# A change to a kernel

A Trainium2 kernel in raw Bass. Each change is traced through the code before it is run; then its result is given, and at the end why.

## The inputs

From the reference program:

~~~python
kernel_name = 'mk_flamingo_gated_d4_seqx_r8_c239d5'
~~~

The reference program's inputs, by name, type and shape:

~~~text
x: float32 [4, 256, 256]
ctx_1024: float32 [4, 256, 128]
fside_BxS2xS2_0: float32 [4, 256, 256]
g_xattn: float32 [4]
g_ffn: float32 [4]
L0_xattn_in_proj_w: float32 [256, 128]
L0_xattn_conv_w: float32 [256, 4]
L0_xattn_conv_b: float32 [256]
L0_xattn_x_proj_w: float32 [40, 256]
L0_xattn_dt_proj_w: float32 [256, 8]
L0_xattn_dt_proj_b: float32 [256]
L0_xattn_A_log: float32 [256, 16]
L0_xattn_D: float32 [256]
L0_ffn_Wr: float32 [8, 256]
L0_ffn_Wg: float32 [8, 176, 256]
L0_ffn_Wu: float32 [8, 176, 256]
L0_ffn_Wd: float32 [8, 256, 176]
L0_ffn_Wsg: float32 [352, 256]
L0_ffn_Wsu: float32 [352, 256]
L0_ffn_Wsd: float32 [256, 352]
L1_ffn_W_up: float32 [1024, 256]
L1_ffn_W_gate: float32 [1024, 256]
L1_ffn_W_down: float32 [256, 1024]
L2_xattn_Wq: float32 [256, 2048]
L2_xattn_Wk: float32 [128, 2048]
L2_xattn_Wv: float32 [128, 2048]
L2_xattn_Wo: float32 [2048, 256]
L2_xattn_gq: float32 [128]
L2_xattn_gk: float32 [128]
L2_ffn_w_gate: float32 [1024, 256]
L2_ffn_w_up: float32 [1024, 256]
L2_ffn_w_down: float32 [256, 1024]
L2_ffn_ln_weight: float32 [1024]
L3_xattn_Wq: float32 [128, 128]
L3_xattn_bq: float32 [128]
L3_xattn_Wk: float32 [128, 128]
L3_xattn_bk: float32 [128]
L3_ffn_w_gate_up: float32 [2048, 256]
L3_ffn_w_proj: float32 [256, 1024]
~~~

## The kernel

This version passes the check below. Parts that the changes do not touch are left out, as marked.

~~~python
from contextlib import ExitStack
import numpy as np
import concourse.bass as bass
from concourse import mybir
F32 = mybir.dt.float32
F32R = mybir.dt.float32r
BF16 = mybir.dt.bfloat16
U32 = mybir.dt.uint32
ALU = mybir.AluOpType
ACT = mybir.ActivationFunctionType
AXX = mybir.AxisListType.X
P = 128
B, S, D = 4, 256, 256
C = 128
NST = 16
DTR = 8
NE, FE, FS = 8, 176, 352
FR = NE * FE
FA = FR + FS
NC1 = (FA + P - 1) // P
NCR = FR // P
F = 1024
NCF = F // P
NH = 16
# ... lines 25 to 37 left out
    def sig(self, key, *label):
        s = self.sem(key)
        seen, n = self.seen[key], self.place[key]
        if label in seen:
            n %= len(seen)
            assert seen[n] == label, (key, label)
        else:
            assert n == len(seen), (key, label)
            seen.append(label)
        self.place[key] = n + 1
        return s, 1
    def at(self, b, key, *label):
        s = self.sem(key)
        if self.known is None:
            return s, 0
        n = self.known[key].index(label) + 1
        if b is None:
            return s, n
        b, ahead = b if isinstance(b, tuple) else (b, 0)
        return s, b * len(self.known[key]) + (ahead * len(self.known[key]) + n)
# ... lines 58 to 60 left out
def interleave(*stages):
    place = {s: next(s) for s in stages}
    while place:
        s = min(place, key=lambda s: place[s])
        at0 = place.pop(s)
        for new in s:
            assert new >= at0
            place[s] = new
            break
def build(nc, a, out, known=None):
    ctx = ExitStack()
    with ctx:
        o = Order(nc, ctx, known)
        sig, at = o.sig, o.at
# ... lines 75 to 85 left out
        identb = sb("identb", [P, P], BF16)
# ... lines 87 to 89 left out
        early = sb("early", [P, FR])
        esel = early[0:72, 0:FR // 2].bitcast(BF16)
        x4, e0 = cut(early, 0, 2, D)
        hT4, e0 = cut(early, e0, 2, S)
        cxT4, e0 = cut(early, e0, S)
        ln_ahead4 = []
        for dims in ((2, 6), (2, 2), (2,), (2,)):
            buf, e0 = cut(early, e0, *dims)
            ln_ahead4.append(buf)
        iota8 = sb("iota8", [P, NE])
# ... lines 100 to 109 left out
        wr = sb("wr", [P, 2, NE])
        first = sb("first", [P, 2 * FA * 2 + NC1 * D])
        wg1, e0 = cut(first, 0, 2, FA)
        wu1, e0 = cut(first, e0, 2, FA)
        wd1, e0 = cut(first, e0, NC1, D)
        wq4, e0 = cut(first, 0, 2, NH * P)
        wk4, e0 = cut(first, e0, NH, P)
        lnw, e0 = cut(first, e0, F)
        kT_tail, e0 = cut(first, e0, 6, S)
        pm_extra, e0 = cut(first, e0, 2, S)
        dg_extra, e0 = cut(first, e0, 2, P)
# ... lines 121 to 139 left out
        fw, e0 = cut(fside, 0, 2, D)
        fwT, e0 = cut(fside, e0, 2, D)
# ... lines 142 to 151 left out
        ssm_u, e0 = cut(sarena, 0, 3, 512)
        sdu, e0 = cut(sarena, e0, 2, S)
        sy, e0 = cut(sarena, e0, 2, S)
        ssm_da = sb("ssm_da", [P, 2, 2, S])
        m4f = m4[:, :, :].rearrange("p a b -> p (a b)")
        sdl, e0 = cut(m4f, 0, 2, S)
        su, e0 = cut(m4f, e0, 2, S)
        zs, e0 = cut(m4f, e0, 2, D)
        cxT0, e0 = cut(m4f, e0, S)
        s_a, e0 = cut(m4f, e0, 2 * S)
        s_b, e0 = cut(m4f, e0, 2 * S)
        s_c, e0 = cut(m4f, e0, 2 * S)
        lnst0, e0 = cut(m4f, e0, 2, 6)
        lnmv0, e0 = cut(m4f, e0, 2, 2)
        lnv0, e0 = cut(m4f, e0, 2)
        lnr0, e0 = cut(m4f, e0, 2)
# ... lines 168 to 181 left out
        lg = sb("lg", [P, 2, NE])
# ... lines 183 to 185 left out
        w1a = sb("w1a", [P, 2, NE])
        w1b = sb("w1b", [P, 2, NE])
# ... lines 188 to 190 left out
        dg2, e0 = cut(arena, 0, 4, P)
        xs2, e0 = cut(arena, e0, 4, D)
        rr2, e0 = cut(arena, e0, 4, D)
        hh2, e0 = cut(arena, e0, 2, D)
        a2a, e0 = cut(arena, e0, 2, P)
        a2, e0 = cut(arena, e0, 2, P)
# ... lines 197 to 203 left out
        qT, e0 = cut(pool0, 0, NH, S)
        kT_head, e0 = cut(pool0, e0, 10, S)
# ... lines 206 to 275 left out
        AT0 = {"in": 1, "ln": 1, "conv": 3, "gate": 3, "silu": 7, "proj": 9, "dt": 11, "plus": 13, "delta": 16}
# ... lines 277 to 299 left out
            def phase_a(b, last):
                one = slice(B - 1, B) if last else bass.ds(b, 1)
                for dst, src in ((cx[:, :, :], "cx"), (cxT[:, :], "cxT"), (fw, "fw"), (fwT, "fwT")):
                    sp.dma_start(flat(dst), a[src][one, :, :].rearrange("o p f -> p (o f)")).then_inc(dma_sem("loadA"), 16)
                if not last:
                    sp.wait_ge(*at(b, "sx.dve", "x", 1))
                    load_ahead(bass.ds(b + 1, 1))
                else:
                    sp.wait_ge(*at(b, "sx.dve", "yg"))
                    for n, src in enumerate(STAGED7):
                        if n:
                            sp.wait_ge(*at(None, "prep.act", "wb", n - 1))
                        sp.dma_start(stage7, a[src]).then_inc(dma_sem("staged7"), 16)
                    sp.wait_ge(*at(None, "prep.act", "wb", 2))
                    sp.wait_ge(*at(b, "s1.pe", "dn", NC1 - 1))
                    sp.dma_start(wq4, a["wq4"].rearrange("p (a b) -> p a b", a=2)).then_inc(dma_sem("w4"), 16)
                    sp.dma_start(wk4, a["wk4"].rearrange("p (a b) -> p a b", a=NH)).then_inc(dma_sem("w4"), 16)
                    sp.dma_start(lnw, a["lnw"]).then_inc(dma_sem("w4"), 16)
                    load_x4(slice(0, 1))
                    sp.wait_ge(*at(b, "s2.dve", "x", 1))
                    load_cx(slice(0, 1))
                    sp.dma_start(wvT, a["wvT"]).then_inc(dma_sem("wvo"), 16)
                    sp.dma_start(wo, a["wo"]).then_inc(dma_sem("wvo"), 16)
                sp.wait_ge(*at(b, "s3.dve", "x", 1))
                sp.dma_start(out[one, :, :].rearrange("o p f -> p (o f)"), flat(xo[:, :, :])).then_inc(dma_sem("storeA"), 16)
                sp.wait_ge(dma_sem("storeA"), b * 16 + 16)
                sp.sem_inc(pace)
            with sp.Fori(0, B - 1) as b:
                phase_a(b, False)
            phase_a(B - 1, True)
            def phase_b(b, last):
                one = slice(B - 1, B) if last else bass.ds(b, 1)
                for dst, src in ((x[:, :, :], out), (cxT[:, :], a["cxT"])):
                    sp.dma_start(flat(dst), src[one, :, :].rearrange("o p f -> p (o f)")).then_inc(dma_sem("loadB"), 16)
                if not last:
                    sp.wait_ge(*at(b, "s4.pe", "kq", NH - 1))
                    load_x4(bass.ds(b + 1, 1))
                    sp.wait_ge(*at(b, "sa.pe", "o", NH - 1))
                    load_cx(bass.ds(b + 1, 1))
                sp.wait_ge(*at(b, "s7.dve", "x", 1))
                sp.dma_start(out[one, :, :].rearrange("o p f -> p (o f)"), flat(xo[:, :, :])).then_inc(dma_sem("storeB"), 16)
                sp.wait_ge(dma_sem("storeB"), b * 16 + 16)
                sp.sem_inc(pace)
            with sp.Fori(0, B - 1) as b:
                phase_b(b, False)
            phase_b(B - 1, True)
            sp.wait_ge(dma_sem("storeB"), 16 * B)
        @block.gpsimd
        def _(pool):
            g = nc.gpsimd
            K = "prep.pool"
            g.memset(mhalf[:, :], -0.5).then_inc(*sig(K, "mh"))
            g.memset(ident[:, :], 0.0).then_inc(*sig(K, "z"))
            g.memset(sel[:, :, :], 0.0).then_inc(*sig(K, "z2"))
            g.memset(ones[:, :], 1.0).then_inc(*sig(K, "ones"))
            g.memset(early[:, :], 0.0).then_inc(*sig(K, "z30"))
            g.memset(w3[:, :, :], 0.0).then_inc(*sig(K, "z31"))
            g.memset(blockmean[:, :], 1.0 / 64).then_inc(*sig(K, "z4"))
            g.memset(phalf[:, :], 0.5).then_inc(*sig(K, "ph"))
            g.memset(eps5[:, :], 1e-5).then_inc(*sig(K, "e5"))
            g.memset(hot[:, :], 0.0).then_inc(*sig(K, "hot0"))
            pool.wait_ge(*at(None, K, "hot0"))
            for i in range(3):
                g.memset(hot[:, 15 + 32 * i:16 + 32 * i], 1.0).then_inc(*sig(K, "hot", i))
            g.memset(xpad[:, :, 0:3], 0.0).then_inc(*sig(K, "xpad"))
            g.memset(ssm_da[:, :, :, 0:1], 0.0).then_inc(*sig(K, "da0"))
            pool.wait_ge(*at(None, K, "da0"))
            g.affine_select(out=ident[:, :], in_=ident[:, :], compare_op=ALU.not_equal, fill=1.0, base=0,
                            pattern=[[-1, P]], channel_multiplier=1).then_inc(*sig(K, "ident"))
            for i in range(3):
                g.affine_select(out=sel[:, :, :], in_=sel[:, :, :], compare_op=ALU.not_equal, fill=1.0,
                                base=-32 * i, pattern=[[-1, NST], [0, P]], channel_multiplier=1
                                ).then_inc(*sig(K, "sel", i))
                pool.wait_ge(*at(None, K, "sel", i))
            lo, hi = blockmean[:, 0:64], blockmean[:, 64:P]
            g.affine_select(out=lo, in_=lo, compare_op=ALU.is_ge, fill=0.0, base=63, pattern=[[0, 64]],
                            channel_multiplier=-1).then_inc(*sig(K, "b0"))
            g.affine_select(out=hi, in_=hi, compare_op=ALU.is_ge, fill=0.0, base=-64, pattern=[[0, 64]],
                            channel_multiplier=1).then_inc(*sig(K, "b1"))
            g.iota(iota8[:, :], [[1, NE]], base=0, channel_multiplier=0,
# ... lines 380 to 396 stand in the diff
                g.tensor_tensor(lnr, lnv, mhalf[:, 0:2], ALU.pow).then_inc(*sig(f"{k}.pool", "lnr"))
            def s0(b):
                yield AT0["ln"]
                ln(b, "s0")
                yield AT0["plus"]
                pool.wait_ge(*at(b, "s0.act", "e1"))
                pool.wait_ge(*at(b, "s0.dve", "g"))
                pool.sem_inc(pace)
                g.tensor_scalar(s_wm, s_e1, 1.0, None, ALU.add).then_inc(*sig("s0.pool", "wm"))
                pool.wait_ge(*at(b, "s0.pool", "wm"))
                pool.wait_ge(*at(b, "s0.dve", "lo"))
                pool.sem_inc(pace)
                g.tensor_scalar(s_w1, s_wm, 1.0, None, ALU.subtract).then_inc(*sig("s0.pool", "w1"))
                yield AT0["plus"] + 1
                pool.wait_ge(*at(b, "s0.pool", "w1"))
                g.tensor_tensor(s_w1, s_e1, s_w1, ALU.subtract).then_inc(*sig("s0.pool", "lost"))
                yield AT0["delta"]
                pool.sem_inc(pace)
                for e in range(2):
                    g.tensor_scalar(sy[:, e, :], su[:, e, :], evec[:, e, 6:7], None, ALU.mult).then_inc(*sig("s0.pool", "yd", e))
                pool.wait_ge(*at(b, "s0.pool", "yd", 1))
                for n in range(NST):
                    yield at_state(n) + 1
                    pool.wait_ge(*at(b, "s0.dve", "hc", n))
                    if n:
                        pool.wait_ge(*at(b, "s0.pool", "y", n - 1))
                    g.tensor_tensor(sy, sy, ssm_u[:, n % 3, :].rearrange("p (e t) -> p e t", e=2), ALU.add).then_inc(*sig("s0.pool", "y", n))
            def s1(b):
                yield AT1["ln"]
                ln(b, "s1")
                for p, c in enumerate(ORDER1):
                    if c < NCR:
                        yield at_chunk(p) + 1
                        pool.wait_ge(*at(b, "s1.dve", "t2", p))
                        pool.wait_ge(*at(b, "r1.act", "wbe", c // 2))
                        if p >= 3:
                            pool.wait_ge(*at(b, "s1.pe", "dn", p - 3))
                        g.tensor_tensor(ac[p % 3][:, :], quarter(t2, p), wb[:, c, :], ALU.mult).then_inc(*sig("s1.pool", "act", p))
            def s2(b):
                yield AT2(0, 0)
                ln(b, "s2")
                for i in range(2):
                    n = 2 - i
                    yield AT2(i, 3)
                    pool.wait_ge(*at(b, "s2.dve", "ratio", i))
                    g.tensor_tensor(v2[:, i, 4:4 + n], v2[:, i, 2:2 + n], phalf[:, 0:n], ALU.pow).then_inc(*sig("s2.pool", "s", i))
            def swiglu(b, k):
                yield AT7["ln"]
                ln(b, k)
                for c in range(NCF):
                    yield at7(c) + 2
                    pool.wait_ge(*at(b, f"{k}.act", "hi", c))
                    if c >= 3:
                        pool.wait_ge(*at(b, f"{k}.pe", "dn", c - 3))
                    g.tensor_tensor(acl[c % 3][:, :], quarter(t2, c), ach[c % 3][:, :].bitcast(F32), ALU.subtract).then_inc(*sig(f"{k}.pool", "lo", c))
                    if k == "s7":
                        pool.wait_ge(*at(b, "s7.act", "sq", c))
                        if c:
                            pool.wait_ge(*at(b, "s7.pool", "ss", c - 1))
                            g.tensor_tensor(ss7[:, :], ss7[:, :], sq4[c % 2], ALU.add).then_inc(*sig("s7.pool", "ss", c))
                        else:
                            pool.sem_inc(pace)
                            g.tensor_copy(ss7[:, :], sq4[0]).then_inc(*sig("s7.pool", "ss", c))
                if k == "s7":
                    yield AT7["end"]
                    pool.wait_ge(*at(b, "s7.dve", "ms"))
                    g.tensor_tensor(s7v[:, 2:4], s7v[:, 0:2], mhalf[:, 0:2], ALU.pow).then_inc(*sig("s7.pool", "r"))
            def s4(b):
                yield AT4["ln"]
                ln(b, "s4")
            def s5(b):
                yield AT5["ln"]
                ln(b, "s5")
                for t in range(2):
                    for f in range(4):
                        c = 4 * t + f
                        yield at5h(c) + 2.6
                        pool.wait_ge(*at(b, "s5.act", "sq", c))
                        part = hs5[t][:, f * S:f * S + S]
                        g.tensor_tensor(part, part, lnw[:, f * S:f * S + S], ALU.mult).then_inc(*sig("s5.pool", "v", c))
                        if f == 0 and t:
                            yield AT5["tail0"] + 1
                            rsqrt5(b, 0)
                yield AT5["tail1"] + 1
                rsqrt5(b, 1)
            def rsqrt5(b, t):
                pool.wait_ge(*at(b, "s5.dve", "ms", t))
                g.tensor_tensor(v5[:, 20 + t:21 + t], v5[:, 18 + t:19 + t], mhalf[:, 0:1], ALU.pow).then_inc(*sig("s5.pool", "r", t))
            def s6(b):
                yield AT6["ln"]
                ln(b, "s6")
            def front(b):
                yield from s1(b)
                yield from s2(b)
                yield from later(swiglu(b, "s3"), A3)
# ... lines 492 to 498 stand in the diff
            pool.wait_ge(dma_sem("w4"), 48)
            def phase_b(b, ahead):
                interleave(rest(b), *([s4((b, 1))] if ahead else []))
                pool.wait_ge(*at(b, "s7.dve", "x", 1))
            def rest(b):
                yield from s5(b)
                yield from s6(b)
                yield from swiglu(b, "s7")
            interleave(s4(0))
            with pool.Fori(0, B - 1) as b:
                phase_b(b, True)
            phase_b(B - 1, False)
        @block.scalar
        def _(act):
            s = nc.scalar
            K = "prep.act"
            act.wait_ge(dma_sem("w0"), NW0)
            s.activation(tg[:, :], gates[:, :], ACT.Tanh).then_inc(*sig(K, "tg"))
            s.activation(nega[:, :, :], evec[:, :, 7:23], ACT.Exp).then_inc(*sig(K, "a"))
            act.wait_ge(*at(None, K, "a"))
            s.activation(nega[:, :, :], nega[:, :, :], ACT.Copy, scale=-1.0).then_inc(*sig(K, "nega"))
            s.activation(tgh[:, :], tg[:, :], ACT.Copy, scale=0.5).then_inc(*sig(K, "tgh"))
            s.activation(hcw[:, :, :], evec[:, :, 0:5], ACT.Copy, scale=0.5).then_inc(*sig(K, "hcw"))
            def ternary():
                for n in range(6):
                    yield at_ternary(n)
                    act.wait_ge(dma_sem(f"staged{n % 2}"), 16 * (n // 2 + 1))
                    if n:
                        act.wait_ge(*at(None, K, "abs", n - 1))
                    s.activation(q7b[2][:, :], stage_slot[n % 2], ACT.Abs, accum_out=wsum[:, n:n + 1]).then_inc(*sig(K, "abs", n))
            def group_ternary():
                for n in range(3):
                    yield at_group(n, -2)
                    act.wait_ge(dma_sem("staged7"), 16 * (n + 1))
                    s.activation(q7b[n][:, :], stage7, ACT.Copy).then_inc(*sig(K, "wb", n))
                    yield at_group(n, -1)
                    act.wait_ge(*at(None, K, "wb", n))
                    if n:
                        act.wait_ge(*at(None, "prep.dve", "q7", n - 1))
                    s.activation(tmpb[0], q7b[n][:, :], ACT.Abs).then_inc(*sig(K, "ab", n))
                    yield at_group(n, 0)
                    s.activation(tmpb[1], q7b[n][:, :], ACT.Sign).then_inc(*sig(K, "sgn", n))
            def evac_hT(b, k, dst=hT[:, :, :], bank=TR):
                act.wait_ge(*at(b, f"{k}.pe", "hT"))
                s.activation(dst, halves(bank), ACT.Copy).then_inc(*sig(f"{k}.act", "hT"))
            def s0(b):
                yield AT0["in"]
                act.wait_ge(*at(b, "s0.pe", "in"))
                s.activation(xpad[:, :, 3:], halves(BC0), ACT.Copy).then_inc(*sig("s0.act", "xpad"))
                yield AT0["gate"]
                act.wait_ge(*at(b, "s0.dve", "h", 1))
                s.activation(zth, zs, ACT.Tanh, scale=0.5).then_inc(*sig("s0.act", "zt"))
                yield AT0["silu"]
                act.wait_ge(*at(b, "s0.dve", "conv"))
                s.activation(sth, hconv, ACT.Tanh).then_inc(*sig("s0.act", "th"))
                yield AT0["proj"]
                act.wait_ge(*at(b, "s0.pe", "dtl"))
                s.activation(dtlo[:, :], BC1[0:DTR, 0:S], ACT.Copy).then_inc(*sig("s0.act", "dtlo"))
                s.activation(bchi[:, :], SX[0:96, :], ACT.Copy).then_inc(*sig("s0.act", "hi"))
                yield AT0["dt"]
                act.wait_ge(*at(b, "s0.pe", "dt"))
                for e in range(2):
                    s.activation(s_e1[:, e * S:e * S + S], BC0[:, e * S:e * S + S], ACT.Abs, bias=evec[:, e, 5:6]).then_inc(*sig("s0.act", "abs", e))
                act.wait_ge(*at(b, "s0.act", "abs", 1))
                s.activation(s_e1, s_e1, ACT.Exp, scale=-1.0).then_inc(*sig("s0.act", "e1"))
                yield AT0["plus"] + 1
                act.wait_ge(*at(b, "s0.pool", "w1"))
                s.activation(s_wm, s_wm, ACT.Ln).then_inc(*sig("s0.act", "l"))
                yield AT0["delta"]
                act.wait_ge(*at(b, "s0.dve", "dl"))
                for n in range(NST):
                    yield at_state(n - 1)
                    if n >= 2:
                        act.wait_ge(*at(b, "s0.dve", "scan", n - 2))
                    for e in range(2):
                        i = s.activation(ssm_da[:, n % 2, e, 1:], sdl[:, e, 1:], ACT.Exp, scale=nega[:, e, n:n + 1])
                    i.then_inc(*sig("s0.act", "da", n))
            def gelu_th(b, k, c, bank, scale):
                act.wait_ge(*at(b, f"{k}.pe", "gu", c))
                if c >= 4:
# ... lines 579 to 707 left out
            def phase_a(b, ahead):
                interleave(routing(b), front(b), s0((b, 1)) if ahead else group_ternary())
                act.wait_ge(*at(b, "s3.dve", "x", 1))
            interleave(s0(0), ternary())
# ... lines 712 to 719 left out
            def phase_b(b, ahead):
                attention(b)
                interleave(rest(b), *([s4((b, 1))] if ahead else []))
# ... lines 723 to 727 left out
            interleave(s4(0))
# ... lines 729 to 732 left out
        def _(pe):
# ... lines 734 to 737 left out
            pe.wait_ge(*at(None, "prep.pool", "identb"))
# ... lines 739 to 767 left out
            def s0(b):
                yield AT0["in"]
                ahead = b[0] * 32 + 64 if isinstance(b, tuple) else 32
                pe.wait_ge(dma_sem("loadS"), ahead)
                for e in range(2):
                    i = mm(BC0[:, e * S:e * S + S], inw[:, e * P:e * P + P], cxT0)
                i.then_inc(*sig("s0.pe", "in"))
                yield AT0["proj"]
                pe.wait_ge(*at(b, "s0.dve", "u"))
                for e in range(2):
                    i = mm(BC1[0:DTR, 0:S], xdt[:, e, :], su[:, e, :], start=e == 0, stop=e == 1)
                for j in range(2):
                    for e in range(2):
                        i = mm(SX[0:96, j * S:j * S + S], xw[:, e, j, :], su[:, e, :], start=e == 0, stop=e == 1)
                i.then_inc(*sig("s0.pe", "dtl"))
                yield AT0["dt"]
                pe.wait_ge(*at(b, "s0.act", "dtlo"))
                for e in range(2):
                    i = mm(BC0[:, e * S:e * S + S], dtw[:, e * P:e * P + P], dtlo[:, :])
                i.then_inc(*sig("s0.pe", "dt"))
                yield AT0["delta"]
                pe.wait_ge(*at(b, "s0.dve", "bc3"))
                for n in range(NST):
                    yield at_state(n - 1)
                    if n >= 2:
                        pe.wait_ge(*at(b, "s0.dve", "hc", n - 2))
                    elif n == 0:
                        pe.wait_ge(*at(b, "s0.act", "abs", 1))
                        pe.wait_ge(*at(b, "s0.dve", "mx", 1))
                    mm(BC[n % 2][:, :], sel[:, n, :], bc3[:, :]).then_inc(*sig("s0.pe", "bc", n))
# ... lines 798 to 803 left out
            def routing(b):
                yield AT1["lg"]
                pe.wait_ge(*at(b, "s1.act", "hT"))
                for t in range(2):
                    for d in range(2):
                        i = mm(TR[:, t * NE:t * NE + NE], hT[:, d, t * P:t * P + P], wr[:, d, :], start=d == 0, stop=d == 1)
# ... lines 810 to 812 left out
                for t in range(2):
                    i = t_.transpose(TRb[0:72, t * P:t * P + P], w3[:, t, :], identb[:, :])
                i.then_inc(*sig("r1.pe", "wT"))
                for j in range(NCR // 2 + 1):
                    yield at_wb(j)
                    pe.wait_ge(*(at(b, "r1.act", "wbe", j - 1) if j else at(b, "r1.act", "wT")))
                    for c in range(2 * j, min(2 * j + 2, NCR)):
                        i = mm(TR[:, c % 2 * S:c % 2 * S + S], esel[:, c * P:c * P + P], w3T[:, :])
# ... lines 821 to 849 left out
            def s2(b):
                yield AT2(0, 2)
                transpose_h(b, "s2")
                for i2 in range(2):
# ... lines 854 to 862 left out
                    for j in range(4):
                        for d in range(n):
                            col = j // 2 * n * S + d * S + j % 2 * P
                            i = t_.transpose(TRb[:, col:col + P], xq2[:, j, d * P:d * P + P], identb[:, :])
# ... lines 867 to 974 left out
            def s5(b):
                yield AT5["qT"]
                pe.wait_ge(*at(b, "s5.dve", "hq"))
                for t in range(2):
                    for d in range(2):
                        i = t_.transpose(TRb[:, d * S + t * P:d * S + t * P + P], hq5[:, t, d * P:d * P + P], identb[:, :])
# ... lines 981 to 983 left out
                def down5(t):
                    pe.wait_ge(*at(b, "s5.dve", "vq", t))
                    bank = (OB if t == 0 else MA)[:, :].bitcast(BF16)
                    for c in range(NCF):
                        i = t_.transpose(bank[:, c * P:c * P + P], vq5[:, t, c * P:c * P + P], identb[:, :])
# ... lines 989 to 1029 left out
            def phase_a(b, ahead):
                finish(b)
                interleave(routing(b), front(b), s0((b, 1)) if ahead else group_ternary())
                pe.wait_ge(*at(b, "s3.dve", "x", 1))
            interleave(s0(0), ternary())
# ... lines 1035 to 1047 left out
            def phase_b(b, ahead):
                attention(b)
                interleave(rest(b), *([s4((b, 1))] if ahead else []))
# ... lines 1051 to 1055 left out
            interleave(s4(0))
# ... lines 1057 to 1060 left out
        def _(dve):
# ... lines 1062 to 1143 left out
            def s0(b):
                K = "s0.dve"
                yield AT0["ln"]
                dve.wait_ge(dma_sem("loadS"), b[0] * 32 + 64 if isinstance(b, tuple) else 32)
                ln_stats(b, "s0", xin)
                yield AT0["ln"] + 1
                ln_apply(b, "s0", xin, zs)
                yield AT0["conv"]
# ... lines 1152 to 1155 left out
                for j in range(1, 4):
                    yield AT0["conv"] + j
# ... lines 1158 to 1162 left out
                yield AT0["silu"]
# ... lines 1164 to 1167 left out
                yield AT0["dt"]
# ... lines 1169 to 1176 left out
                yield AT0["plus"]
# ... lines 1178 to 1182 left out
                yield AT0["plus"] + 1
# ... lines 1184 to 1186 left out
                yield AT0["delta"]
# ... lines 1188 to 1231 left out
            def routing(b):
# ... lines 1233 to 1235 left out
                v.tensor_copy(lg[:, :, :], TR[:, 0:2 * NE].rearrange("p (t e) -> p t e", t=2)).then_inc(*sig(K, "lg"))
# ... lines 1237 to 1265 left out
                v.tensor_copy(w3[:, :, 0:NE], w1b[:, :, :]).then_inc(*sig(K, "whi"))
                dve.wait_ge(*at(b, K, "whi"))
                v.tensor_tensor(w1a[:, :, :], w1b[:, :, :], w3[:, :, 0:NE], ALU.subtract).then_inc(*sig(K, "wrest"))
                dve.wait_ge(*at(b, K, "wrest"))
                v.tensor_copy(w3[:, :, 32:32 + NE], w1a[:, :, :]).then_inc(*sig(K, "wmid"))
                dve.wait_ge(*at(b, K, "wmid"))
                v.tensor_tensor(w3[:, :, 64:64 + NE], w1a[:, :, :], w3[:, :, 32:32 + NE], ALU.subtract).then_inc(*sig(K, "w"))
# ... lines 1273 to 1520 left out
            def phase_a(b, ahead):
                finish(b)
                interleave(routing(b), front(b), s0((b, 1)) if ahead else group_ternary())
            interleave(s0(0), ternary())
# ... lines 1525 to 1527 left out
            def phase_b(b, ahead):
                attention(b)
                interleave(rest(b), *([s4((b, 1))] if ahead else []))
# ... lines 1531 to 1534 left out
            interleave(s4(0))
# ... lines 1536 to 1541 left out
def kernel(**inputs):
# ... lines 1543 to 1550 left out
    wd = np.concatenate([i["L0_ffn_Wd"].transpose(0, 2, 1).reshape(FR, D), i["L0_ffn_Wsd"].T,
                         np.zeros((NC1 * P - FA, D), xp.dtype)])
    tokens = lambda t: t.reshape(B, 2, P, -1).transpose(0, 2, 1, 3).reshape(B, P, -1)
    arrays = {
# ... lines 1555 to 1565 left out
        "wg1": chunks(np.concatenate([i["L0_ffn_Wg"].reshape(FR, D), i["L0_ffn_Wsg"]]).T, 2),
        "wu1": chunks(np.concatenate([i["L0_ffn_Wu"].reshape(FR, D), i["L0_ffn_Wsu"]]).T, 2),
# ... lines 1568 to 1596 left out
~~~

## The check

Each version is built for the chip and then run in the instruction-level simulator with its race detector on. The run must end, and the outputs must be finite and agree with the reference within bounds. A version can fail by a data race, a semaphore race, a deadlock, NaN or inf, wrong values, a read of memory that it has not written, or a refusal by the build. The simulator fills memory that was never written with NaN and refuses most reads of bytes that still belong to an earlier tile. The race detector takes semaphore waits and drains, with what follows from them, as order. Queue order serves between TensorE's matmuls and transposes, except in the row-tile case below; on another engine it does not order a compute instruction's write after an earlier compute instruction's read, whatever the distance. It also counts as data races, when nothing orders them, two engines on one PSUM bank and 32-partition quadrant, reads included; two matmuls from different row tiles of one tiling mode into one bank and quadrant; and two Pool instructions in which different Q7 cores both read or both write the same 16 partitions, the cores being counted from each operand's start partition. A wait on an engine's compute instruction covers its earlier compute instructions. Most reads of SBUF or PSUM bytes last written under another tensor's name are refused, padding included.

## Change 1, to the kernel above

~~~diff
--- before.py
+++ after.py
@@ -380,17 +380,19 @@
                    allow_small_or_imprecise_dtypes=True).then_inc(*sig(K, "iota"))
             pool.wait_ge(*at(None, K, "iota"))
             g.tensor_copy(identb[:, :], ident[:, :]).then_inc(*sig(K, "identb"))
-            pool.wait_ge(*at(None, K, "identb"))
-            for i in range(3):
-                rows = esel[32 * i:32 * i + NE, :]
-                g.memset(rows, 1.0).then_inc(*sig(K, "e0", i))
-                pool.wait_ge(*at(None, K, "e0", i))
-                g.affine_select(out=rows, in_=rows, compare_op=ALU.is_ge, fill=0.0, base=0,
-                                pattern=[[1, FR]], channel_multiplier=-FE).then_inc(*sig(K, "e1", i))
-                pool.wait_ge(*at(None, K, "e1", i))
-                g.affine_select(out=rows, in_=rows, compare_op=ALU.is_ge, fill=0.0, base=FE - 1,
-                                pattern=[[-1, FR]], channel_multiplier=FE).then_inc(*sig(K, "esel", i))
-                pool.wait_ge(*at(None, K, "esel", i))
+            def routes():
+                for i in range(3):
+                    yield AT0["delta"] + 1 + 0.1 * i
+                    pool.wait_ge(*at(0, "s0.pool", "yd", 1))
+                    rows = esel[32 * i:32 * i + NE, :]
+                    g.memset(rows, 1.0).then_inc(*sig(K, "e0", i))
+                    pool.wait_ge(*at(None, K, "e0", i))
+                    g.affine_select(out=rows, in_=rows, compare_op=ALU.is_ge, fill=0.0, base=0,
+                                    pattern=[[1, FR]], channel_multiplier=-FE).then_inc(*sig(K, "e1", i))
+                    pool.wait_ge(*at(None, K, "e1", i))
+                    g.affine_select(out=rows, in_=rows, compare_op=ALU.is_ge, fill=0.0, base=FE - 1,
+                                    pattern=[[-1, FR]], channel_multiplier=FE).then_inc(*sig(K, "esel", i))
+                    pool.wait_ge(*at(None, K, "esel", i))
             def ln(b, k):
                 _, _, lnv, lnr = ln_bufs(k)
                 pool.wait_ge(*at(b, f"{k}.dve", "lnv"))
@@ -492,7 +494,7 @@
             def phase_a(b, ahead):
                 interleave(front(b), *([s0((b, 1))] if ahead else []))
                 pool.wait_ge(*at(b, "s3.dve", "x", 1))
-            interleave(s0(0))
+            interleave(s0(0), routes())
             with pool.Fori(0, B - 1) as b:
                 phase_a(b, True)
             phase_a(B - 1, False)
~~~

### Trace

1. The diff, hunk by hunk.
   - Hunk 1 removes Pool's `pool.wait_ge(*at(None, K, "identb"))`. It moves the three passes that build `esel` (memset, two `affine_select`, `prep.pool` labels e0, e1, esel) into a generator `routes()`. The yields are at `AT0["delta"] + 1 + 0.1 * i`, each followed by a wait on `s0.pool` "yd" 1.
   - Hunk 2 turns `interleave(s0(0))` into `interleave(s0(0), routes())`. No buffer, shape, bank or tag changes.

2. Emission order. `AT0["delta"]` is 16, so `routes()` starts at place 17, then 17.1 and 17.2. Pool's `s0(0)` passes places 1, 13, 14 and 16. At 16 it emits "yd" 0 and 1, waits for "yd" 1, and yields `at_state(0) + 1`. `interleave` picks the lowest place, so `routes` cannot run before "yd" 1 has been emitted. The places 17, 17.1, 17.2 rise, so `assert new >= at0` holds in that generator.

3. Semaphore values. In the first `s0`, `s0.pool` gets lnr 1, wm 2, w1 3, lost 4, yd0 5, yd1 6. `at(0, "s0.pool", "yd", 1)` gives b = 0, so the wait is for 6. Only Pool raises this semaphore and six increments precede the wait, so it can be met. On `prep.pool`, identb keeps its number and e0, e1, esel follow in the same sequence. The printed `routes()` adds three labels per trip: e0 0, e1 0, esel 0, and so on to esel 2, nine in all. The `seen` list is the same as before, and `sig` adds no new label. A wait for identb on PE keeps its value and is met before `s0` begins.

4. Could Pool hang another engine? Before the change, the nine `esel` instructions stood ahead of every `s0.pool` increment. Now they stand behind yd1, so `s0.pool` values arrive earlier. The nine instructions wait only on Pool's own earlier instructions. The printed waiter on `prep.pool` from another engine, `pe.wait_ge(*at(None, "prep.pool", "identb"))`, does not need them. Whether a left-out line waits for "esel" before `s0` is not shown. One inside routing would be satisfied, since `phase_a` comes after the prologue. No printed cycle arises.

5. The removed identb wait. Pool's next instruction is now lnr of `s0`: `g.tensor_tensor(lnr, lnv, mhalf[:, 0:2], ALU.pow)`. It reads `mhalf`, written by memset "mh", and the wait for "hot0" follows that memset. It does not touch `identb` or `ident`. Both instructions start at partition 0, so each Q7 core stays on its own 16 partitions. The Trainium skill's GPSIMD page says consecutive Pool instructions are no barrier between cores, but here no core needs another's bytes. `phalf`, `sel`, `blockmean` and the `ssm_da` zero column were written before the wait for "iota", which covers them.

6. Is the zeroing of `early` still ordered before the rows? `g.memset(early[:, :], 0.0)` is "z30", before hot0. The wait for hot0 covers it, as does the wait for yd1. The rows memset at `esel[32:40]` starts at partition 32. Counted from its start its work belongs to core 0, while "z30" on those partitions belonged to core 2. The wait for "yd" 1 stands between them, so that pair is ordered.

7. The same core question for neighbours within `routes`. For i = 0, e0 waits, e1 waits and esel waits, each for its own completion. For i = 1 the memset follows the wait for esel 0, and for i = 2 the one for esel 1. The last wait, esel 2, stands before whatever Pool emits next. A full-partition `s0` instruction emitted after it is ordered. A full-partition one between two passes would not be completed for the next pass, because the "yd" wait is too early to cover "y" 0. That needs `at_state(0) + 1` at most 17.2.

8. Can "y" 0 fall there? ACT and PE yield `at_state(n - 1)` for n = 0 after `AT0["delta"]`, so `at_state(-1)` is at least 16. `at_state(0) + 1` is then at least 17 if the places do not fall, and one state step above 17. It lands at or before 17.2 only with a step of at most 0.2; a tie at 17 would put `routes` first for pass 0 only. The definition of `at_state` is left out. With a step of 1, the value is 18 and all three passes precede "y" 0. The printed lines give no sign of the small step. This remains an open point, with low weight.

9. The bytes of `esel`. It is `early[0:72, 0:704]` as bf16, 1408 columns. The overlapping cuts are `x4` (floats 0 to 511) and `hT4` (512 to 1023). `load_x4` in phase A appears only in the `last` branch, after the wait for `s1.pe` "dn" and the `w4` loads. Phase B uses the rest. In `s0` the printed operands include `sy`, `su`, `s_e1`, `s_wm`, `evec`, and they lie in `m4f`, `sarena` or their own tensors. Writing `esel` beside `s0` on the other engines touches nothing they touch.

10. The reader: PE's routing does `mm(TR..., esel[:, c * P:c * P + P], w3T[:, :])`, with no printed wait for "esel". Formerly any `s0.pool` wait covered it; which one does now? `routing` first waits for `s1.act` "hT", which waits for `s1.pe` "hT", the transpose of the normalised x. That normalisation uses `lnr` from Pool's `ln(b, "s1")`, emitted in `phase_a` after the whole prologue. A wait on that Pool instruction covers its earlier ones, esel 2 included. The DVE lines applying `lnr` are left out, but the value has no other source. "y" 15 gives a second path through the final `sy` value. A middle chunk, c = 5, reads columns 640 to 767, and the last, c = 10, reads 1280 to 1407; both lie under the same chain. Rows 8 to 31 and 40 to 63 keep the zeros of "z30", covered likewise.

11. Content. The instructions and their patterns are unchanged: ones, then `is_ge` with `-FE`, then `is_ge` with base 175. Operands are SBUF on Pool, which is legal. The values equal those before.

12. Weighing. The riskiest new access is PE's read of `esel` in the first routing, since the early `s0.pool` waits no longer cover its writes; Pool's `s1` lnr, later in Pool's program, closes it. The second is the partition-32 memset after full-partition Pool work, closed by the wait for "yd" 1 unless a state place falls between 17 and 17.2. The forecast is a pass.

Verdict before the run: it passes the check (chance of passing: 86 in 100).

### Result

The version passed the check.

## Why change 1 passed

A near version deadlocked:

~~~text
DeadlockException: Deadlock detected!
simulate(): machine quiescent with 29 timeline(s) still parked — deadlock:
  core 0 I-1049: parked on SemWait { wait: SyncWait { sync_type: semaphore, id: 125, ant_name: Some("s0_dve"), wait_mode: sem_ge_imm, wait_value: Some(38), wait_reg: None }, receive_overhead_ns: 8 }
  core 0 I-2579: parked on SemWait { wait: SyncWait { sync_type: semaphore, id: 125, ant_name: Some("s0_dve"), wait_mode: sem_ge_imm, wait_value: Some(37), wait_reg: None }, receive_overhead_ns: 29 }
[cut]
~~~

From that version to this one:

~~~diff
--- before.py
+++ after.py
@@ -383,5 +383,5 @@
             def routes():
                 for i in range(3):
-                    yield AT0["delta"] + 0.1 * i
+                    yield AT0["delta"] + 1 + 0.1 * i
                     pool.wait_ge(*at(0, "s0.pool", "yd", 1))
                     rows = esel[32 * i:32 * i + NE, :]
~~~

The fragile place is where `routes()` enters Pool's prologue. Its first instruction is `pool.wait_ge(*at(0, "s0.pool", "yd", 1))`, a wait for 6 on a semaphore that only Pool raises: lnr 1, wm 2, w1 3, lost 4, yd 5 and 6.

`interleave` emits the stage with the lowest place. `place.pop(s)` and the later `place[s] = new` move a stage that has run behind the others, so at equal places the waiting stage goes first. In the near version `routes()` stood at 16, and `s0(0)` arrived at 16 from 14. `routes()` won the tie, so the wait for 6 came before both "yd" instructions in Pool's own program, with the value at 4. Pool could never pass it.

In this version `yield AT0["delta"] + 1 + 0.1 * i` puts `routes()` at 17. `s0(0)` at 16 emits both "yd" increments first.

The message shows waits on `s0_dve` for 38 and 37. These are likely engines downstream of Pool; the Pool wait is not in the printed part. The deciding rule comes from the code.

The first read of `esel` holds because Pool's `s1` work follows the whole prologue.

On a chip. No chip run of this version is shown, and a pass in the simulator leaves that open.

The trace in hindsight. Step 2 decided it: `s0(0)` emits "yd" 1 at 16, before `routes()` at 17. Step 3 supplies the matching value 6. Step 12 ranks other accesses as riskiest, although the near version's fault was this placement.

Step 9 is false in "Phase B uses the rest": phase B's `load_x4(bass.ds(b + 1, 1))` refills `x4`, floats 0 to 511 of `early`, which overlap `esel` at floats 0 to 703.

Step 8 rests on the left-out `at_state`, step 9 on unprinted cuts for `s_e1` and `s_wm`, and step 10 on left-out `s1` lines and an unprinted reader of `sy`. The pass settles, for the checker, the doubts about "y" 0 among the passes and about a left-out wait for "esel".

To carry over. When a block that waits on its own engine's semaphore becomes a stage of an interleaver, work out the emission order, ties included, and check that the awaited increments are emitted before the wait.
